# A change to a kernel

A Trainium2 kernel in raw Bass. Each change is traced through the code before it is run; then its result is given, and at the end why.

## The inputs

From the reference program:

~~~python
kernel_name = 'mk_seq_postln_d1_jaxref_r8_4b2c8f'
~~~

The reference program's inputs, by name, type and shape:

~~~text
L0_attn_hidden: float32 [4, 1024, 128]
L0_attn_norm1_w: float32 [128]
L0_attn_norm2_w: float32 [128]
L0_attn_g_wq: float32 [128, 128]
L0_attn_g_kv_down: float32 [128, 32]
L0_attn_g_k_up: float32 [32, 32]
L0_attn_g_v_up: float32 [32, 32]
L0_attn_g_wo: float32 [128, 128]
L0_attn_l_wq: float32 [128, 128]
L0_attn_l_wk: float32 [128, 32]
L0_attn_l_wv: float32 [128, 32]
L0_attn_l_wo: float32 [128, 128]
L0_ffn_sg_w: float32 [256, 128]
L0_ffn_su_w: float32 [256, 128]
L0_ffn_sd_w: float32 [128, 256]
L0_ffn_router_w: float32 [8, 128]
L0_ffn_routing_bias: float32 [8]
L0_ffn_wg: float32 [8, 256, 128]
L0_ffn_wu: float32 [8, 256, 128]
L0_ffn_wd: float32 [8, 128, 256]
~~~

## The kernel

This version passes the check below. Parts that the changes do not touch are left out, as marked.

~~~python
import math
from contextlib import ExitStack
import concourse.bass as bass
from concourse import mybir
F32 = mybir.dt.float32
U32 = mybir.dt.uint32
F16 = mybir.dt.float16
ALU = mybir.AluOpType
ACT = mybir.ActivationFunctionType
AX = mybir.AxisListType
P = 128
D = 128
# ... lines 13 to 19 left out
TILES = B * TPB
WINDOW = 32
CT = 4
CN = CT * P
CHUNKS = TILES // CT
# ... lines 25 to 38 left out
def nth(steps, name):
    return steps.index(name) + 1
# ... lines 41 to 76 left out
LATE = CHUNKS - 2
# ... lines 78 to 84 left out
CHOOSE = [(17, 'choose_exp'), (18, 'choose', 'prob'), (20, 'choose', 'first'), (22, 'choose', 'second'), (23, 'choose', 'third'), (26, 'choose_rank'), (25, 'choose', 'weights'), (29, 'choose', 'totals'), (29, 'choose', 'scan'), (32, 'choose', 'slots'), (34, 'choose', 'slot1'), (36, 'choose', 'slot2'), (42, 'choose', 'blocks'), (46, 'choose', 'ends'), (51, 'choose', 'starts'), (54, 'choose', 'past'), (58, 'choose', 'rows'), (63, 'choose', 'experts')]
# ... lines 86 to 88 left out
SECOND_INSIDE = [(15, 'choose_exp'), (17, 'choose', 'prob'), (18, 'choose', 'first'), (20, 'choose', 'second'), (21, 'choose', 'third'), (25, 'choose', 'weights'), (25, 'choose_rank'), (33, 'choose', 'totals'), (33, 'choose', 'scan'), (35, 'choose', 'slots'), (35, 'choose', 'slot1'), (36, 'choose', 'slot2')]
# ... lines 90 to 92 left out
P_DVE = [["one_plus", "prob", "top1", "is1", "place1", "first1", "mark", "pick1", "others",
# ... lines 94 to 98 left out
         *(f"ends{n}" for n in END_SHIFTS[part]), "start", "gap", "jump", "past", "leap", "block", "place", "row",
# ... lines 100 to 137 left out
FILLED = {0: (1, 0), 1: (1, 1), 3: (2, 0)}
FILL_PAIRS = [c * CT // 2 + pair for c in FILLED for pair in range(CT // 2)]
# ... lines 140 to 144 left out
class Steps:
    def __init__(self, engine, steps, semaphore, value):
        self.engine, self.steps, self.semaphore, self.value = engine, steps, semaphore, value
    def __call__(self, name, instruction, *operands):
        before = self.value(nth(self.steps, name) - 1)
        if not isinstance(before, int) or before:
            self.engine.wait_ge(self.semaphore, before)
        instruction(*operands).then_inc(self.semaphore, 1)
def picked(part, name):
    return nth(P_DVE[part], name)
def choice_tiles(sb):
    most, positions, entries = max(SHARE_TILES), max(SHARE_POSITIONS), max(LISTS)
    v = {n: sb(f"route_{n}", [P, most, EXPERTS]) for n in
         ("prob", "is_", "place", "pick1", "others", "pick2", "picks", "slot")}
# ... lines 159 to 162 left out
    v.update(over=sb("over", [P, EXPERTS, TILES]), base=sb("base", [P, EXPERTS]), avail=sb("avail", [P, EXPERTS]),
             early=sb("early", [P, EXPERTS]), early_left=sb("early_left", [P, EXPERTS]), taken=sb("taken", [P, entries + 1]),
             start=sb("start", [P, entries + 1]), jump=sb("jump", [P, entries]), clipped=sb("clipped", [P, entries + 1]),
             block=sb("block", [P, positions]), expert=sb("expert", [P, POSITIONS]))
    return v
def choose(dve, st, v, part, p_dve, ranked, stage):
    step = Steps(dve, P_DVE[part], p_dve, lambda n: n)
# ... lines 170 to 174 left out
    prob, is_, place, pick1, others, pick2, picks, slot = (
        v[n][:, 0:tiles, :] for n in ("prob", "is_", "place", "pick1", "others", "pick2", "picks", "slot"))
# ... lines 177 to 180 left out
    index, marked, table, base = st["index"], st["marked"], st["table"], v["base"]
# ... lines 182 to 192 left out
    if stage == "prob":
# ... lines 194 to 196 left out
    if stage == "first":
        step("is1", dve.tensor_tensor, is_, prob, wide(top1), ALU.is_equal)
        step("place1", dve.tensor_tensor, place, is_, per_tile(rank), ALU.mult)
        step("first1", dve.tensor_reduce, first, place, AX.X, ALU.max)
        step("mark", dve.tensor_scalar, marked[:, of_part, FIRST_EXPERT], first, -1.0, float(EXPERTS + 1), ALU.mult,
             ALU.add)
        step("pick1", dve.tensor_tensor, pick1, place, wide(first), ALU.is_equal)
    if stage == "second":
        step("others", dve.scalar_tensor_tensor, others, pick1, -4.0, prob, ALU.mult, ALU.add)
        step("top2", dve.tensor_reduce, top2, others, AX.X, ALU.max)
        step("is2", dve.tensor_tensor, is_, others, wide(top2), ALU.is_equal)
        step("place2", dve.tensor_tensor, place, is_, per_tile(rank), ALU.mult)
    if stage == "third":
        step("first2", dve.tensor_reduce, first, place, AX.X, ALU.max)
        step("pick2", dve.tensor_tensor, pick2, place, wide(first), ALU.is_equal)
        step("picks", dve.tensor_tensor, picks, pick1, pick2, ALU.add)
    if stage == "totals":
        step("totals", dve.tensor_copy, scan[0][:, SCAN:SCAN + tiles, :], ranked[1])
        step("earlier", dve.tensor_copy, slot, ranked[0])
    if stage == "scan":
        for n, shift in enumerate(SHIFTS[part]):
            step(f"scan{shift}", dve.tensor_tensor, scan[(n + 1) % 2][:, SCAN:SCAN + tiles, :],
                 scan[n % 2][:, SCAN:SCAN + tiles, :], scan[n % 2][:, SCAN - shift:SCAN - shift + tiles, :], ALU.add)
    if stage == "slots":
# ... lines 221 to 223 left out
    if stage == "slot1":
        step("chosen1", dve.tensor_tensor, is_, slot, pick1, ALU.mult)
        step("slot1", dve.tensor_reduce, slot1, is_, AX.X, ALU.add)
        step("chosen2", dve.tensor_tensor, is_, slot, pick2, ALU.mult)
        step("slot2", dve.tensor_reduce, slot2, is_, AX.X, ALU.add)
    if stage == "slot2":
        step("index1", dve.tensor_copy, index[:, of_part, 0], slot1)
        step("index2", dve.tensor_copy, index[:, of_part, 1], slot2)
    if stage == "blocks":
# ... lines 233 to 248 left out
    if stage == "ends":
        for n, shift in enumerate(END_SHIFTS[part]):
            step(f"ends{shift}", dve.tensor_tensor, ends[(n + 1) % 2][:, ENDS:ENDS + entries],
                 ends[n % 2][:, ENDS:ENDS + entries], ends[n % 2][:, ENDS - shift:ENDS - shift + entries], ALU.add)
    if stage == "starts":
# ... lines 254 to 257 left out
    if stage == "past":
        step("past", dve.tensor_tensor, past, per_entry(st["numbers"][:, 0:positions], entries),
             per_position(cum[:, ENDS:ENDS + entries], entries), ALU.is_ge)
        step("leap", dve.tensor_tensor, past, past, per_position(jump[:, 0:entries], entries), ALU.mult)
        step("block", dve.tensor_reduce, block, past, AX.X, ALU.add)
    if stage == "rows":
        step("place", dve.scalar_tensor_tensor, block, block, start[:, 0:1], st["numbers"][:, 0:positions], ALU.add, ALU.add)
        step("row", dve.tensor_scalar, st["row_table"][:, of_stage], block, float(P), None, ALU.mult)
        step("owners", dve.tensor_tensor, owners, per_entry(block, EXPERTS), per_position(st["regions"], EXPERTS), ALU.is_ge)
    if stage == "experts":
        step("expert", dve.tensor_reduce, expert, owners, AX.X, ALU.add)
        step("weights_at", dve.tensor_scalar, expert, expert, float(EXPERTS - 1), 1.0, ALU.min, ALU.add)
        step("table", dve.tensor_scalar, table[:, of_stage], expert, float(WEIGHTS), None, ALU.mult)
# ... lines 271 to 279 left out
    if stage == "weights":
        step("total", dve.tensor_tensor, total, top1, top2, ALU.add)
        step("inverse", dve.reciprocal, total, total)
        step("weight2", dve.tensor_tensor, marked[:, of_part, WEIGHT], top2, total, ALU.mult)
        step("gain", dve.tensor_tensor, top1, top1, top2, ALU.subtract)
        step("weight1", dve.tensor_tensor, marked[:, of_part, GAIN_AT], top1, total, ALU.mult)
def slot_order():
    order, step, local = [], FIRST_STEP, iter((1, b, qt) for b in range(B) for qt in range(TPB))
# ... lines 288 to 312 left out
def attention_layers(nc, st):
# ... lines 314 to 322 left out
    for n, (tile, kt, pair, step) in enumerate(order):
# ... lines 324 to 365 left out
    before = {}
    for q in sorted(range(QTILES), key=first_weighed.get):
        before[q] = next((p for p in sorted(range(QTILES), key=first_weighed.get, reverse=True)
                          if bank_of[p] == bank_of[q] and first_weighed[p] < first_weighed[q]), None)
# ... lines 370 to 378 left out
        return PREPARE_SMALL if chunk in SMALL else PREPARE_FIRST if chunk == (0, 0, CT) else PREPARE_LOCAL if chunk[0] else PREPARE
    def stages_beside(starts, route_starts=()):
        beside = {}
        for k, start in enumerate(route_starts):
            for when, *stage in ROUTE + (INSIDE[chosen_after[k]] if k in chosen_after else []):
                beside.setdefault(start + when, []).append((ROUTED[k], *stage))
        for chunk, start in zip(CHUNK_ORDER, starts):
            for when, *stage in table_of(chunk):
                if stage[0] in ("send_values", "spread_keys") and not chunk[0]:
                    continue
                beside.setdefault(start + when, []).append((chunk, *stage))
        return beside
    def banks_of(starts, route_starts=()):
        bank_for, free_from, beside = {}, [min(starts)] * SIDES, stages_beside(starts, route_starts)
        start_of = dict(zip(CHUNK_ORDER, starts)) | dict(zip(ROUTED, route_starts))
        moved_at = [{tuple(stage): when for when, *stage in PREPARE + ROUTE + (INSIDE[chosen_after[k]] if k in chosen_after else [])}
                    for k in range(LATE)]
        for s in sorted(beside):
            for chunk, *stage in beside[s]:
                if stage[0] not in SIDE_MOVES:
                    continue
                bank = free_from.index(min(free_from))
# ... lines 401 to 403 left out
                moved = (SIDE_MOVES[stage[0]], *(("totals",) if stage[0] == "choose_rank" else stage[1:]))
                of_table = moved_at[k] if chunk[0] == 2 else {tuple(stage): when for when, *stage in table_of(chunk)}
                free_from[bank] = start_of[chunk] + of_table[moved] + 1
                bank_for[chunk, *stage] = bank
# ... lines 408 to 417 left out
    for chunk, start in zip(CHUNK_ORDER, starts):
# ... lines 419 to 428 left out
    for first, entries in ((starts[-1], FILL), (slot_step[N - LAST_LOCALS], FILL_END)):
        for when, *stage in entries:
            fills.setdefault(first + when, []).append(stage)
# ... lines 432 to 435 left out
    with ExitStack() as ctx:
# ... lines 437 to 440 left out
        def sem(name):
            return ctx.enter_context(nc.semaphore(name))
# ... lines 443 to 447 left out
        on = sb("on", [P, P // VW, REP, HD])
# ... lines 449 to 472 left out
        mean, rstd, spare = (sb(n, [P, CT]) for n in ("mean", "rstd", "spare"))
# ... lines 474 to 484 left out
        fill_gates, fill_silus, fill_ups, fill_hiddens, fill_downs, fill_moves, fill_adds = (
            sem(n) for n in ("fill_gates", "fill_silus", "fill_ups", "fill_hiddens", "fill_downs", "fill_moves", "fill_adds"))
        by_head = pairs[:].rearrange("p t s g i d -> p (t s g) i d")
        scored, exped, shut, banded, weighed = (sem(n) for n in ("scored", "exped", "shut", "banded", "weighed"))
        sums_turned, inverses, heads_ready, heads_turned, y_ready, added = (
            sem(n) for n in ("sums_turned", "inverses", "heads_ready", "heads_turned", "y_ready", "added"))
        squared, summed, logged, inverted = (sem(n) for n in ("squared", "summed", "logged", "inverted"))
        xn_ready, xt_turned, xt_ready, projected, rope, roped_ready = (
            sem(n) for n in ("xn_ready", "xt_turned", "xt_ready", "projected", "rope", "roped_ready"))
        head_squared, head_logged, head_inverted, norm, split, paired, turned, parts_out = (
            sem(n) for n in ("head_squared", "head_logged", "head_inverted", "norm", "split", "paired",
                             "turned", "parts_out"))
        values_out, keys_out = (sem(n) for n in ("values_out", "keys_out"))
        rows_cleared = sem("rows_cleared")
        r_loaded, r_dve, r_powered, r_turned, r_moved, r_logits, route_made = (
            sem(n) for n in ("r_loaded", "r_dve", "r_powered", "r_turned", "r_moved", "r_logits",
                             "route_made"))
        p_dve, p_exped, p_ranked = (st[n] for n in ("p_dve", "p_exped", "p_ranked"))
        R_STEPS = (["sum"] + [f"stats{t}" for t in range(CT)] + [f"moments{t}" for t in range(CT)]
                   + ["var_eps"] + [f"token{t}" for t in range(CT)] + ["logit"])
        TOKEN = f"token{CT - 1}"
        values_zeroed, blocks_zeroed, values_cleared, band_made, cleared = (
            sem(n) for n in ("values_zeroed", "blocks_zeroed", "values_cleared", "band_made", "cleared"))
        def after(engine, semaphore, value):
            if value > 0:
                engine.wait_ge(semaphore, value)
        def rope_value(k, h, name):
            return (halves_before[k] + h) * len(ROPE) + nth(ROPE, name)
        def norm_value(k, name):
            return k * len(NORM) + nth(NORM, name)
# ... lines 515 to 518 left out
        def turn_value(k, j):
            return turns_before(k) + (TURNS - 1, 0, 1).index(j) + 1
        def route_value(k, name):
            return k * len(R_STEPS) + nth(R_STEPS, name)
        def side_route(chunk):
            return ps_p[bank_for[chunk, "route_turn"]][:]
        def routed_tokens(k):
            if k not in FILLED:
                return r_tokens[:]
            b, half_of = FILLED[k]
# ... lines 529 to 557 left out
        def at_every_step(attend, stages):
            for s in STEPS_ALL:
                for part, place in zip(attend, PLACES):
                    part(s)
                    for chunk, name, *where in beside.get(s + place, []):
# ... lines 563 to 569 left out
        def _(sp):
# ... lines 571 to 592 left out
            def load_routed(k):
                after(sp, r_dve, route_value(k - 1, "sum"))
# ... lines 595 to 608 left out
        def _(pool):
# ... lines 610 to 612 left out
            def square(chunk, k):
# ... lines 614 to 620 left out
                after(pool, summed, SUM * (k - 1) + 1)
                pool.tensor_tensor(sq[:, 0:size_of(chunk), :], x[:, tiles_of(chunk), :], x[:, tiles_of(chunk), :], ALU.mult
                                   ).then_inc(squared, 1)
                issued(squared, k + 1)
            def scale(chunk, k):
                pool.wait_ge(summed, SUM * (k + 1))
                after(pool, xt_turned, k)
                n = size_of(chunk)
                pool.tensor_tensor(xn[:, 0:n, :], x[:, tiles_of(chunk), :], rstd[:, 0:n].unsqueeze(2).to_broadcast([P, n, D]),
                                   ALU.mult).then_inc(xn_ready, 1)
                issued(xn_ready, k + 1)
            def add(chunk, k):
                cols = slice(0, size_of(chunk) * QK)
                pool.wait_ge(rope, rope_value(k, last_half(chunk), "sine_odd"))
                after(pool, norm, norm_value(k - 1, "normed"))
                pool.tensor_tensor(roped[:, cols], roped[:, cols], tsin[:, cols], ALU.add).then_inc(roped_ready, 1)
                issued(roped_ready, k + 1)
            def square_heads(chunk, k):
                pool.wait_ge(roped_ready, k + 1)
                after(pool, split, SPLITS * k)
                cols = slice(0, size_of(chunk) * QK)
                pool.tensor_tensor(sqh[:, cols], roped[:, cols], roped[:, cols], ALU.mult).then_inc(head_squared, 1)
# ... lines 643 to 652 left out
            def spread_keys(chunk, k):
# ... lines 654 to 658 left out
                for part in range(FINAL):
                    after(pool, st["dispatched"][part], sent[part])
# ... lines 661 to 719 left out
            def route_power(chunk, k):
                pool.wait_ge(r_dve, route_value(k, "var_eps"))
                pool.tensor_tensor(r_rstd[:], r_rstd[:], half[:, 0:CT], ALU.pow).then_inc(r_powered, 1)
                issued(r_powered, k + 1)
            def send(chunk, k, i):
# ... lines 725 to 731 left out
                pool.indirect_dma_start(
                    st["x_rows"], bass.IndirectOffsetOnAxis(ap=st["index"][:, t, n:n + 1], axis=0), st["marked"][:, t, :], None
                ).then_inc(st["dispatched"][part], 16)
                sent[part] = 16 * (i + 1)
            def fill_hidden(n):
                pool.wait_ge(fill_silus, n + 1)
                pool.wait_ge(fill_ups, n + 1)
                after(pool, fill_downs, n - FILL_BUFFERS + 1)
                if not n:
                    pool.wait_ge(weighed, batch_weighed(1, 2))
                pool.tensor_tensor(fill_hidden_to[n % FILL_BUFFERS], fill_up_to[n % FILL_BUFFERS], fill_gated_to[n % FILL_BUFFERS],
                                   ALU.mult).then_inc(fill_hiddens, 1)
# ... lines 744 to 769 left out
        def _(act):
            def invert(chunk, k):
                act.wait_ge(summed, SUM * k + 2)
                after(act, xn_ready, k)
                of = slice(0, size_of(chunk))
                act.activation(rstd[:, of], mean[:, of], ACT.Ln).then_inc(logged, 1)
                act.wait_ge(logged, k + 1)
                act.activation(rstd[:, of], rstd[:, of], ACT.Exp, scale=-0.5).then_inc(inverted, 1)
# ... lines 778 to 801 left out
            def route_move(chunk, k):
                act.wait_ge(r_turned, k + 1)
                if k in FILLED:
                    act.wait_ge(weighed, batch_weighed(0, FILLED[k][0]))
                else:
                    after(act, r_logits, k)
# ... lines 808 to 812 left out
            def fill_gated(n):
# ... lines 814 to 816 left out
                after(act, fill_hiddens, n - FILL_BUFFERS + 1)
# ... lines 818 to 829 left out
        def _(dve):
            def refine(value, of, spare, semaphore, done, gain=1.0):
                steps = [(dve.tensor_tensor, spare, value, value, ALU.mult),
                         (dve.tensor_tensor, spare, spare, of, ALU.mult),
                         (dve.tensor_scalar, spare, spare, -0.5 * gain, 1.5 * gain, ALU.mult, ALU.add),
                         (dve.tensor_tensor, value, value, spare, ALU.mult)]
# ... lines 836 to 839 left out
            def sum_squares(chunk, k):
# ... lines 841 to 844 left out
                dve.tensor_scalar(mean[:, of], mean[:, of], 1.0 / D, RMS_EPS, ALU.mult, ALU.add).then_inc(summed, 1)
            def refine_tokens(chunk, k):
                dve.wait_ge(inverted, k + 1)
                of = slice(0, size_of(chunk))
                refine(rstd[:, of], mean[:, of], spare[:, of], summed, SUM * k + 2)
            def move_tokens(chunk, k):
# ... lines 851 to 855 left out
                after(dve, projected, halves_before[k])
                cols = slice(0, size_of(chunk) * P)
                dve.tensor_scalar(xt[:, cols], side_tokens(chunk)[:, cols], st["norm_w"][chunk[0]][:], None, ALU.mult
                                  ).then_inc(xt_ready, 1)
            def rotate(chunk, k, h):
# ... lines 861 to 864 left out
                after(dve, norm, norm_value(k - 1, "normed"))
# ... lines 866 to 872 left out
                dve.tensor_tensor(roped[:, cols].rearrange("p (t h d) -> p t h d", t=n, d=HD),
                                  pq.rearrange("p t (h d) -> p t h d", d=HD), cs, ALU.mult).then_inc(rope, 1)
                out = tsin[:, cols].rearrange("p (t h i two) -> p t h i two", t=n, i=HD // 2, two=2)
                sn = sin[:, tile:tile + n, :].rearrange("p t (i two) -> p t i two", two=2)
                for to in range(2):
                    dve.tensor_tensor(out[:, :, :, :, to], half[:, :, :, :, 1 - to],
                                      sn[:, :, :, to].unsqueeze(2).to_broadcast([P, n, QK // HD, HD // 2]),
                                      ALU.mult).then_inc(rope, 1)
                values = side_projected(chunk, h)[:, 0:n, QK:PROJ]
                if layer:
                    after(dve, values_out, VALUES_SENT * local_number[chunk])
# ... lines 884 to 891 left out
            def sum_heads(chunk, k):
# ... lines 893 to 896 left out
                dve.tensor_scalar(hs[:, of], hs[:, of], 1.0 / HD, RMS_EPS, ALU.mult, ALU.add).then_inc(norm, 1)
            def normalise(chunk, k):
# ... lines 899 to 903 left out
                dve.tensor_tensor(heads(sqh[:, cols]), heads(roped[:, cols]),
                                  hi[:, 0:n].unsqueeze(2).to_broadcast([P, n, HD]),
                                  ALU.mult).then_inc(norm, 1)
            def split_heads(chunk, k):
                dve.wait_ge(norm, norm_value(k, "normed"))
                after(dve, turned, turns_before(k))
# ... lines 910 to 914 left out
            def move_parts(chunk, k, j):
# ... lines 916 to 919 left out
                if j == TURNS - 1:
                    if layer:
                        after(dve, keys_out, GROUPS * local_number[chunk])
# ... lines 923 to 927 left out
            def turn_sums(q):
                dve.wait_ge(weighed, tile_weighed[q])
                after(dve, heads_ready, q)
                dve.transpose(sums[:].rearrange("p r b v -> p (r b v)"), sums_bank(q).rearrange("p r q -> p (r q)")
                              ).then_inc(sums_turned, 1)
            def heads_of(q):
# ... lines 934 to 937 left out
                after(dve, heads_turned, q)
                dve.tensor_tensor(on[:].rearrange("p b r d -> p r b d"), sums[:, :, :, 0:HD],
                                  inverse.unsqueeze(3).to_broadcast([P, REP, P // VW, HD]),
                                  ALU.mult).then_inc(heads_ready, 1)
                dve.wait_ge(heads_ready, q + 1)
                after(dve, y_ready, q - 1)
# ... lines 944 to 949 left out
            def band_of(n):
# ... lines 951 to 953 left out
                dve.tensor_tensor(probs_at(n, 0, SLOT_COLS), probs_at(n, 0, SLOT_COLS), band[:], ALU.mult
# ... lines 955 to 966 left out
            def route_step(k):
                return Steps(dve, R_STEPS, r_dve, lambda n, k=k: k * len(R_STEPS) + n)
# ... lines 969 to 977 left out
            def route_moments(chunk, k):
                for t in range(CT):
                    route_step(k)(f"moments{t}", dve.bn_aggr, r_moments[:, t, :], r_stats[:, t, :])
                route_step(k)("var_eps", dve.tensor_scalar, r_rstd[:], r_moments[:, :, 1], LN_EPS, None, ALU.add)
            def route_token(chunk, k):
                dve.wait_ge(r_powered, k + 1)
                for t in range(CT):
                    of = x[:, tiles_of(chunk).start + t, :]
                    route_step(k)(f"token{t}", dve.tensor_scalar, of, of, r_moments[:, t, 0:1], r_rstd[:, t:t + 1],
                                  ALU.subtract, ALU.mult)
# ... lines 988 to 995 left out
            def choose_stage(chunk, k, stage):
                part = chosen_after[k]
                if stage == "prob":
                    dve.wait_ge(p_exped[part], 1)
                if stage == "totals":
                    dve.wait_ge(p_ranked[part], 1)
                    dve.wait_ge(route_made, ROUTE_MADE)
                ranked = [side_ranks(chunk)[:, n] for n in range(2)] if stage == "totals" else None
                choose(dve, st, choice, part, p_dve[part], ranked, stage)
# ... lines 1005 to 1010 left out
        def _(pe):
            side_free = [None] * SIDES
            open_tiles = []
            def warm(*place):
                products, bank = WARM.get(place, (0, None))
# ... lines 1016 to 1084 left out
            def score(n):
# ... lines 1086 to 1093 left out
                after(pe, exped, n - RING_SLOTS + 1)
# ... lines 1095 to 1157 left out
            def fill_gate(n):
# ... lines 1159 to 1161 left out
                after(pe, fill_ups, n - RING_SLOTS + 1)
# ... lines 1163 to 1166 left out
            def fill_down(n):
# ... lines 1168 to 1171 left out
                after(pe, fill_moves, n - 1)
# ... lines 1173 to 1188 left out
            at_every_step((attend_scores, attend_heads, attend_sums), {"turn_tokens": turn_tokens, "project": project_tokens,
                                   "turn_parts": turn_parts, "route_turn": route_turn, "route_logits": route_logits,
                                   "choose_rank": choose_rank, "fill_gate": fill_gate, "fill_down": fill_down})
PAIRS = POSITIONS // 2
SHARE_PAIRS = tuple(end // 2 for end in SHARE_ENDS)
EARLY_PAIRS = -(-EARLY_POSITIONS // 2)
RING = 8
GROUP = 4
SHARED_FIRST = [8, 9, 10, 11]
SHARED_LAST = [j for j in range(TILES // 2) if j not in SHARED_FIRST + FILL_PAIRS]
SEQUENCE = ([("shared", j) for j in SHARED_FIRST] + [("routed", m) for m in range(PAIRS)] + [("shared", j) for j in SHARED_LAST])
ROUTED_AT = {m: n for n, (kind, m) in enumerate(SEQUENCE) if kind == "routed"}
SHARED_AT = {j: n for n, (kind, j) in enumerate(SEQUENCE) if kind == "shared"}
MARKED_AT = {ROUTED_AT[m] + 2: m // GROUP for m in range(0, PAIRS, GROUP)}
LATE_BEGIN = 0
LATE_MOMENTS = 2
LATE_SHIFT = 4
LATE_TOKENS = {5: (0, 2), 6: (2, 5), 7: (5, 8)}
LATE_TURNS = (8, 9)
LOGITS_AT = 10
LATE_EXP_AT = 10
FINAL_SENDS = 9
PICK_AT = {1: {'blocks': 5, 'ends': 7, 'starts': 7, 'past': 7, 'rows': 8, 'experts': 8}, 2: {'prob': 10, 'first': 10, 'second': 11, 'third': 11, 'weights': 11, 'totals': 12, 'scan': 12, 'slots': 12, 'slot1': 13, 'slot2': 13, 'blocks': 14, 'ends': 14, 'starts': 16, 'past': 19, 'rows': 20, 'experts': 20}}
TURN_AT = {c: SHARED_AT[c * CT // 2] - 3 if c * CT // 2 in SHARED_LAST else SHARED_FIRST.index(c * CT // 2) // 2 - 1
           for c in range(LATE) if c not in FILLED} | {c: LATE_TURNS[c - LATE] for c in range(LATE, CHUNKS)}
GATHERED_AT = {0: 34, 1: 36, 3: 38, 2: 40, 6: 45, 4: 46, 7: 47, 5: 49}
LAST = 2
IN_TIME = [f for f, when in GATHERED_AT.items() if f not in FILLED and when <= SHARED_AT[2 * f] + LAST]
END_AT = {f: SHARED_AT[2 * f + 1] + LAST if f in IN_TIME else when + 1 for f, when in GATHERED_AT.items()}
# ... lines 1218 to 1223 stand in the diff
    x, ident, weights, choice = (st[k] for k in ("x", "ident", "weights", "choice"))
    index, table, x_rows, dispatched = (st[k] for k in ("index", "table", "x_rows", "dispatched"))
    late = slice(LATE * CT, CHUNKS * CT)
    MARKS = ["is_first", "to_row", "gain", "weight"]
    END = (["first", "second"] + [f"{name}{t}" for pair in range(CT // 2) for name in ("stats", "moments")
                                  for t in range(2 * pair, 2 * pair + 2)] + ["var_eps", "shift"])
    LATE_TILES = (CHUNKS - LATE) * CT
    LATE_STEPS = (["sum"] + [f"stats{t}" for t in range(LATE_TILES)] + [f"moments{t}" for t in range(LATE_TILES)]
                  + ["var_eps", "shift", "logit"])
    with ExitStack() as ctx:
        def sb(name, shape, dt=F32):
            return ctx.enter_context(nc.sbuf_tensor(name, shape, dt))
        def ps(name, shape, dt=F32):
            return ctx.enter_context(nc.psum_tensor(name, shape, dt))
        def sem(name):
            return ctx.enter_context(nc.semaphore(name))
        x_in = sb("x_in", [P, LATE_TILES, D])
        choice["past"] = sb("past", [P, SHARE_POSITIONS[FINAL] * LISTS[FINAL]])
        tokens_t = sb("tokens_t", [P, TILES, P])
        acc = sb("acc", [P, TILES, D])
        rows = sb("rows", [P, RING, 2, ROW])
        rows_t = [sb(f"rows_t{p}", [P, 2, P]) for p in range(2)]
        gated = [sb(f"gated{p}", [P, 2, FF]) for p in range(2)]
        hidden = [sb(f"hidden{p}", [P, 2, FF]) for p in range(2)]
        hidden_t = [sb(f"hidden_t{p}", [P, 2, 2, P]) for p in range(2)]
        y = [sb(f"y{m}", [P, 2, D]) for m in range(PAIRS)]
        to_row, of_weight = sb("to_row", [P, PAIRS, 2], U32), sb("of_weight", [P, PAIRS, 2])
        is_first = sb("is_first", [P, GROUP, 2])
        chosen_y = [sb(f"chosen_y{f}", [P, CT, 2, D]) for f in range(CHUNKS)]
        result = [sb(f"result{p}", [P, CT, D]) for p in range(RESULTS)]
        stats = [sb(f"stats{f}", [P, CT, 6]) for f in range(CHUNKS)]
        moments = [sb(f"moments{f}", [P, CT, 2]) for f in range(CHUNKS)]
        rstd, shift = ([sb(f"{n}{f}", [P, CT]) for f in range(CHUNKS)] for n in ("rstd", "shift"))
        l_stats, l_moments = sb("l_stats", [P, LATE_TILES, 6]), sb("l_moments", [P, LATE_TILES, 2])
        l_rstd, l_shift = (sb(n, [P, LATE_TILES]) for n in ("l_rstd", "l_shift"))
        y_rows = nc.dram_tensor("y_rows", [2 * TILES * P + 2 * EXPERTS * P, D], F32).ap()
        ps_gu = [ps(f"ps_gu{p}", [P, 2, 2 * FF]) for p in range(2)]
        ps_h = ps("ps_h", [P, 2, 2, P])
        ps_y = ps("ps_y", [P, 2, D])
        ps_x = ps("ps_x", [P, CT, P])
        ps_r = ps("ps_r", [P, 3, SHARE_TILES[FINAL], EXPERTS])
        x_loaded, l_dve, l_powered, l_tokens, l_logits = (
            sem(n) for n in ("x_loaded", "l_dve", "l_powered", "l_tokens", "l_logits"))
        p_dve, p_exped, p_ranked = (st[n] for n in ("p_dve", "p_exped", "p_ranked"))
        rows_loaded = [sem(f"rows_loaded{p}") for p in range(RING)]
        marks_read = sem("marks_read")
        y_sent = [sem(f"y_sent{half}") for half in range(2)]
        rows_turned, rows_moved, tokens_turned, tokens_moved = (
            sem(n) for n in ("rows_turned", "rows_moved", "tokens_turned", "tokens_moved"))
        gates, silus, hiddens, h_turned, h_moved, downs, y_out = (
# ... lines 1274 to 1285 stand in the diff
            return int(m >= EARLY_PAIRS)
        def chunk(c):
            return slice(c * CT, (c + 1) * CT)
        def routed(n):
            return SEQUENCE[n][0] == "routed"
        def routed_before(n):
            return sum(kind == "routed" for kind, _ in SEQUENCE[:max(n, 0)])
        def gate(n):
            return ps_gu[n % 2][:, :, 0:FF] if routed(n) else ps_gu[n % 2][:, 0].rearrange("p (t f) -> p t f", f=FF)
        def up(n):
            return ps_gu[n % 2][:, :, FF:] if routed(n) else ps_gu[n % 2][:, 1].rearrange("p (t f) -> p t f", f=FF)
        def beside(n):
            return n > ROUTED_AT[PAIRS - 1] and n % 2 == 1
        def y_of(n):
            return ps_h[:].rearrange("p f t n -> p (f t n)")[:, 0:2 * D].rearrange("p (t d) -> p t d", d=D) if beside(n) else ps_y[:]
        def y_before(n):
            return max([k for k in range(n) if beside(k) == beside(n)], default=-1)
        def turned_at(step):
            return [c for c, when in TURN_AT.items() if when == step]
        TURNED = sorted(TURN_AT, key=TURN_AT.get)
        block = ctx.enter_context(nc.Block())
        @block.sync
        def _(sp):
            sp.dma_start(x_in[:], st["hidden_tiles"][:, late, :]).then_inc(x_loaded, 16)
            def load_chosen(half):
                sp.wait_ge(y_sent[half], 16 * 2 * (PAIRS - EARLY_PAIRS if half else EARLY_PAIRS))
                for f in [f for f in GATHERED_AT if (f >= SHARE_CHUNKS[0]) == bool(half)]:
                    of = y_rows[2 * f * CN:2 * (f + 1) * CN, :].rearrange("(t p k) d -> p t k d", p=P, k=2)
                    sp.dma_start(chosen_y[f][:], of).then_inc(chosen[f], 16)
            row_at = [sp.alloc_register(f"row{k}") for k in range(2 * GROUP)]
            for m in range(PAIRS):
                if m % GROUP == 0:
                    after(sp, p_dve[part_of(m)], picked(part_of(m), "row"))
                    sp.load(row_at, st["row_table"][0:1, 2 * m:2 * (m + GROUP)])
                    first_rows = [sp.snap(r, min_val=0, max_val=(X_BLOCKS - 1) * P) for r in row_at]
                if m == 0 or m in SHARE_PAIRS:
                    sp.wait_ge(dispatched[part_of(m)], 16 * 2 * SHARE_TILES[part_of(m)])
                after(sp, rows_turned, m - RING + 1)
                after(sp, marks_read, len(MARKS) * ((m - RING) // GROUP + 1))
                for t in range(2):
                    sp.dma_start(rows[:, m % RING, t, :], x_rows[bass.ds(first_rows[2 * (m % GROUP) + t], P), :]
                                 ).then_inc(rows_loaded[m % RING], 16)
                if m == FINALS_AFTER:
                    load_chosen(0)
            load_chosen(1)
            for p in range(RESULTS):
                sp.wait_ge(out_stored[p], 16 * CHUNKS // RESULTS)
        @block.gpsimd
        def _(pool):
            def late_power():
                pool.wait_ge(l_dve, nth(LATE_STEPS, "var_eps"))
                pool.tensor_tensor(l_rstd[:], l_rstd[:], st["half"][:], ALU.pow).then_inc(l_powered, 1)
            def dispatch():
                pool.wait_ge(p_dve[FINAL], picked(FINAL, "index2"))
                pool.wait_ge(l_tokens, LATE_TILES)
                for t in range(SHARE_FIRST[FINAL], TILES):
                    for k in range(2):
                        pool.indirect_dma_start(
                            x_rows, bass.IndirectOffsetOnAxis(ap=index[:, t, k:k + 1], axis=0), st["marked"][:, t, :], None
                        ).then_inc(dispatched[FINAL], 16)
            def send_y(m):
                pool.wait_ge(y_out, ROUTED_AT[m] + 1)
                for t in range(2):
                    pool.indirect_dma_start(
# ... lines 1350 to 1357 stand in the diff
                    pool.indirect_dma_start(
                        x_rows, bass.IndirectOffsetOnAxis(ap=index[:, t, k:k + 1], axis=0), st["marked"][:, t, :], None
                    ).then_inc(dispatched[1], 16)
            dispatch_rest()
            late_power()
            for m in range(PAIRS):
                if m == FINAL_SENDS:
                    dispatch()
                if m in POWER_BEFORE:
                    power(POWER_BEFORE[m])
# ... lines 1368 to 1373 stand in the diff
            def silu(n):
                act.wait_ge(gates, n + 1)
                after(act, hiddens, n - 1)
                act.activation(gated[n % 2][:], gate(n), ACT.Silu).then_inc(silus, 1)
            def move_rows(m):
                act.wait_ge(rows_turned, m + 1)
                after(act, gates, ROUTED_AT[m] - 1)
                act.activation(rows_t[m % 2][:], ps_x[:, 0:2, :], ACT.Copy).then_inc(rows_moved, 1)
            def move_tokens(c):
                act.wait_ge(tokens_turned, TURNED.index(c) + 1)
                act.activation(tokens_t[:, chunk(c), :], ps_x[:], ACT.Copy).then_inc(tokens_moved, 1)
            def move_hidden(n):
                act.wait_ge(h_turned, SEQUENCE[n][1] + 1)
                after(act, downs, n - 1)
# ... lines 1388 to 1401 stand in the diff
                act.wait_ge(l_dve, nth(LATE_STEPS, "shift"))
                for t in range(begin, end):
                    of = x[:, LATE * CT + t, :]
                    act.activation(of, of, ACT.Identity, bias=l_shift[:, t:t + 1], scale=l_rstd[:, t:t + 1]).then_inc(l_tokens, 1)
            for c in turned_at(-1):
                move_tokens(c)
            for step in STEPS:
                if step < len(SEQUENCE):
                    silu(step)
                    if step + 1 < len(SEQUENCE) and routed(step + 1):
                        move_rows(SEQUENCE[step + 1][1])
                if 0 <= step - 1 < len(SEQUENCE) and routed(step - 1):
                    move_hidden(step - 1)
                if step in LATE_TOKENS:
                    late_tokens(*LATE_TOKENS[step])
                for c in turned_at(step):
                    move_tokens(c)
                if step == LATE_EXP_AT:
                    act.wait_ge(l_dve, nth(LATE_STEPS, "logit"))
                    act.activation(choice["logits"][FINAL][:], choice["logits"][FINAL][:], ACT.Exp, scale=-1.0).then_inc(p_exped[FINAL], 1)
                for f in [f for f, when in END_AT.items() if when + END_STEPS[f] == step]:
                    normed(f)
                    store_result(f)
        @block.vector
        def _(dve):
# ... lines 1427 to 1433 stand in the diff
                    step(f"stats{t}", dve.bn_stats, stats[f][:, t, :], acc[:, f * CT + t, :])
                for t in range(2 * pair, 2 * pair + 2):
                    step(f"moments{t}", dve.bn_aggr, moments[f][:, t, :], stats[f][:, t, :])
            def multiply(n):
                dve.wait_ge(silus, n + 1)
                if routed(n):
                    after(dve, h_turned, routed_before(n - 1))
                    to = hidden[n % 2][:]
                else:
                    after(dve, downs, n - 1)
                    to = hidden_t[n % 2][:].rearrange("p f t n -> p f (t n)")
                dve.tensor_tensor(to, up(n), gated[n % 2][:], ALU.mult).then_inc(hiddens, 1)
            def move_y(n):
                dve.wait_ge(downs, n + 1)
                kind, m = SEQUENCE[n]
                if kind == "routed":
                    dve.wait_ge(marks_read, len(MARKS) * (m // GROUP + 1))
                    dve.tensor_tensor(y[m][:], y_of(n), of_weight[:, m, :].unsqueeze(2).to_broadcast([P, 2, D]), ALU.mult
                                      ).then_inc(y_out, 1)
                    return
                c = m * 2 // CT
                if c in IN_TIME:
                    dve.wait_ge(f_dve[c], nth(END, "second"))
                base = acc if c in IN_TIME else x
                pair = slice(2 * m, 2 * m + 2)
                dve.tensor_tensor(acc[:, pair, :], base[:, pair, :], y_of(n), ALU.add).then_inc(y_out, 1)
                if c in IN_TIME:
                    dve.wait_ge(y_out, n + 1)
                    end_pair(c, m % 2)
            def read_marks(g):
                pairs = slice(g * GROUP, (g + 1) * GROUP)
                step = Steps(dve, MARKS, marks_read, lambda n: g * len(MARKS) + n)
                for m in range(g * GROUP, (g + 1) * GROUP):
                    dve.wait_ge(rows_loaded[m % RING], 32 * (m // RING + 1))
                if g * GROUP in SHARE_PAIRS:
                    part = part_of(g * GROUP)
                    dve.wait_ge(p_dve[part], picked(part, "weights_at"))
                of = rows[:, g * GROUP % RING:g * GROUP % RING + GROUP, :, :]
                step("is_first", dve.tensor_tensor, is_first[:], of[:, :, :, FIRST_EXPERT],
                     choice["expert"][:, 2 * g * GROUP:2 * (g + 1) * GROUP].rearrange("p (m t) -> p m t", t=2), ALU.is_equal)
                step("to_row", dve.scalar_tensor_tensor, to_row[:, pairs, :], is_first[:], -1.0, of[:, :, :, TO_ROW], ALU.mult,
                     ALU.add)
                step("gain", dve.tensor_tensor, is_first[:], is_first[:], of[:, :, :, GAIN_AT], ALU.mult)
# ... lines 1477 to 1488 stand in the diff
                if n in MARKED_AT:
                    read_marks(MARKED_AT[n])
                if 0 <= n - LAST < len(SEQUENCE):
                    move_y(n - LAST)
                if n == LATE_BEGIN:
                    dve.wait_ge(x_loaded, 16)
                    late_step()("sum", dve.tensor_tensor, x[:, late, :], x[:, late, :], x_in[:], ALU.add)
                    for t in range(LATE_TILES):
                        late_step()(f"stats{t}", dve.bn_stats, l_stats[:, t, :], x[:, LATE * CT + t, :])
                if n == LATE_MOMENTS:
                    for t in range(LATE_TILES):
                        late_step()(f"moments{t}", dve.bn_aggr, l_moments[:, t, :], l_stats[:, t, :])
                    late_step()("var_eps", dve.tensor_scalar, l_rstd[:], l_moments[:, :, 1], LN_EPS, None, ALU.add)
                if n == LATE_SHIFT:
                    dve.wait_ge(l_powered, 1)
                    late_step()("shift", dve.scalar_tensor_tensor, l_shift[:], l_moments[:, :, 0], -1.0, l_rstd[:], ALU.mult, ALU.mult)
                if n == LOGITS_AT:
                    dve.wait_ge(l_logits, 1)
                    late_step()("logit", dve.tensor_tensor, choice["logits"][FINAL][:], ps_r[:, 0],
                                st["bias"][:].unsqueeze(1).to_broadcast([P, LATE_TILES, EXPERTS]), ALU.add)
                for part, stage in [(part, stage) for part, at in PICK_AT.items() for stage, when in at.items() if when == n]:
                    if stage == "prob":
                        dve.wait_ge(p_exped[part], 1)
                    if stage == "totals":
                        dve.wait_ge(p_ranked[part], 1)
                    choose(dve, st, choice, part, p_dve[part], [ps_r[:, 1 + k] for k in range(2)], stage)
                for f in [f for f, when in GATHERED_AT.items() if when == n]:
                    combine(f, n)
                for f in [f for f, when in END_AT.items() if when == n]:
                    if f not in IN_TIME:
                        for pair in range(CT // 2):
                            end_pair(f, pair)
                    end_step(f)("var_eps", dve.tensor_scalar, rstd[f][:], moments[f][:, :, 1], LN_EPS, None, ALU.add)
                for f in [f for f, when in END_AT.items() if when + END_STEPS[f] - 1 == n]:
# ... lines 1523 to 1528 stand in the diff
            weights_at, side_moved = {}, {}
            def side_free():
                for semaphore, value in side_moved.values():
                    pe.wait_ge(semaphore, value)
            def load_weights(m):
                if m in SHARE_PAIRS:
                    pe.wait_ge(p_dve[part_of(m)], picked(part_of(m), "table"))
                of = ahead[m // GROUP % 2]
                pe.load(of, table[0:1, 2 * m:2 * (m + GROUP)])
                for k in range(GROUP):
                    weights_at[m + k] = [pe.snap(r, min_val=0, max_val=EXPERTS * WEIGHTS) for r in of[2 * k:2 * k + 2]]
            def gate_up(n):
                kind, m = SEQUENCE[n]
                if kind == "routed":
                    pe.wait_ge(rows_moved, m + 1)
                else:
                    pe.wait_ge(tokens_moved, TURNED.index(2 * m // CT) + 1)
                after(pe, hiddens, n - 1)
                if kind == "routed":
                    for t, e in enumerate(weights_at[m]):
                        last = pe.matmul(ps_gu[n % 2][:, t, :], rows_t[m % 2][:, t, :], weights[:, bass.ds(e, 2 * FF)],
                                         start=True, stop=True)
                else:
                    for f in range(2 * FF // P):
                        last = pe.matmul(ps_gu[n % 2][:, f // 2, f % 2 * 2 * P:(f % 2 + 1) * 2 * P],
                                         weights[:, f * P:(f + 1) * P], tokens_t[:, 2 * m:2 * m + 2, :], start=True, stop=True)
                last.then_inc(gates, 1)
            def turn_hidden(n):
                pe.wait_ge(hiddens, n + 1)
                after(pe, h_moved, SEQUENCE[n][1])
# ... lines 1559 to 1569 left out
            def turn_tokens(c):
                side_free()
                side_moved["tokens"] = (tokens_moved, TURNED.index(c) + 1)
# ... lines 1573 to 1575 left out
            def down(n):
# ... lines 1577 to 1581 left out
                after(pe, y_out, y_before(n) + 1)
# ... lines 1583 to 1594 left out
            for n in STEPS:
# ... lines 1596 to 1608 left out
                if n == LOGITS_AT:
                    pe.wait_ge(tokens_moved, TURNED.index(CHUNKS - 1) + 1)
# ... lines 1611 to 1620 left out
def setup_phase(nc, ins, st):
    with ExitStack() as ctx:
# ... lines 1623 to 1634 left out
        second = [
# ... lines 1636 to 1642 left out
        def _(sp):
# ... lines 1644 to 1647 left out
            for to, of in second:
# ... lines 1649 to 1673 left out
def program(nc, ins, out):
    with ExitStack() as ctx:
# ... lines 1676 to 1689 left out
        st.update(
# ... lines 1691 to 1696 left out
            x=st["marked"][:, :, 0:D], ids=sb("ids", [P, TILES]), index=sb("index", [P, TILES, 2], U32),
            table=sb("table", [P, POSITIONS], U32), row_table=sb("row_table", [P, POSITIONS], U32), earlier=sb("earlier", [P, P]), ones=sb("ones", [P, P]),
            dispatched=[ctx.enter_context(nc.semaphore(f"dispatched{part}")) for part in range(SHARES)],
            x_rows=nc.dram_tensor("x_rows", [X_BLOCKS * P, ROW], F32).ap(),
# ... lines 1701 to 1707 left out
        st.update(rank=views["rank"], numbers=views["numbers"], regions=views["regions"], first_slots=views["first_slots"],
                  origins=[views["origins"], views["origins_twice"]],
                  multiples=views["multiples"].rearrange("p (e m) -> p e m", e=EXPERTS))
# ... lines 1711 to 1726 left out
def kernel(**inputs):
# ... lines 1728 to 1763 left out
    return run_bass_kernel_spmd(nc, [arrays], core_ids=[0]).results[0]["out"]
~~~

## The check

Each version is built for the chip and then run in the instruction-level simulator with its race detector on. The run must end, and the outputs must be finite and agree with the reference within bounds. A version can fail by a data race, a semaphore race, a deadlock, NaN or inf, wrong values, a read of memory that it has not written, or a refusal by the build. The simulator fills memory that was never written with NaN and refuses most reads of bytes that still belong to an earlier tile.

## Change 1, to the kernel above

~~~diff
--- before.py
+++ after.py
@@ -1218,6 +1218,8 @@
 END_STEPS = {f: 6 if f in FILLED else 2 for f in END_AT}
 POWER_BEFORE = {END_AT[f] - SHARED_AT[SHARED_FIRST[-1]] - LAST: f for f in FILLED}
 FINALS_AFTER = PAIRS - 1
+JOINED_LAST = 3
+DVE_TILES = 2
 RESULTS = 4
 STEPS = range(0, len(SEQUENCE) + 7)
 def expert_phase(nc, ins, out, st):
@@ -1274,12 +1276,16 @@
             sem(n) for n in ("gates", "silus", "hiddens", "h_turned", "h_moved", "downs", "y_out"))
         chosen = [sem(f"chosen{f}") for f in range(CHUNKS)]
         f_dve = [sem(f"f_dve{f}") for f in range(CHUNKS)]
+        y_joined, by_vector = sem("y_joined"), sem("by_vector")
         f_rstd, f_result, out_stored = sem("f_rstd"), sem("f_result"), [sem(f"out_stored{p}") for p in range(RESULTS)]
         results = sorted(END_AT, key=END_AT.get)
         powers = results
+        joined = [f for f in results if f not in IN_TIME and f not in FILLED][-JOINED_LAST:]
         def after(engine, semaphore, value):
             if value > 0:
                 engine.wait_ge(semaphore, value)
+        def end_of(f):
+            return [stage for stage in END if stage != "second" or f not in joined]
         def part_of(m):
             return sum(m >= end for end in SHARE_PAIRS)
         def half_of(m):
@@ -1350,8 +1356,11 @@
                         y_rows, bass.IndirectOffsetOnAxis(ap=to_row[:, m, t:t + 1], axis=0), y[m][:, t, :], None
                     ).then_inc(y_sent[half_of(m)], 16)
             def power(f):
-                pool.wait_ge(f_dve[f], nth(END, "var_eps"))
+                pool.wait_ge(f_dve[f], nth(end_of(f), "var_eps"))
                 pool.tensor_tensor(rstd[f][:], rstd[f][:], st["half"][:, 0:CT], ALU.pow).then_inc(f_rstd, 1)
+            def join(f):
+                pool.wait_ge(chosen[f], 16)
+                pool.tensor_tensor(chosen_y[f][:, :, 0, :], chosen_y[f][:, :, 0, :], chosen_y[f][:, :, 1, :], ALU.add).then_inc(y_joined, 1)
             def dispatch_rest():
                 for i in range(SENT_INSIDE, 2 * SHARE_TILES[1]):
                     t, k = SHARE_FIRST[1] + i // 2, i % 2
@@ -1368,6 +1377,10 @@
                 send_y(m)
             for f in results:
                 if f not in FILLED:
+                    following = results[results.index(f) + 1:results.index(f) + 2]
+                    for late in following:
+                        if late in joined:
+                            join(late)
                     power(f)
         @block.scalar
         def _(act):
@@ -1388,14 +1401,16 @@
                 act.activation(hidden_t[n % 2][:], ps_h[:], ACT.Copy).then_inc(h_moved, 1)
             def store_result(f):
                 place = results.index(f)
-                act.wait_ge(f_result, CT * (place + 1))
+                act.wait_ge(f_result, CT * (place + 1) - (DVE_TILES if f == results[-1] else 0))
+                if f == results[-1]:
+                    act.wait_ge(by_vector, DVE_TILES)
                 act.dma_start(out.rearrange("b (t p) d -> p (b t) d", p=P)[:, chunk(f), :], result[place % RESULTS][:]
                               ).then_inc(out_stored[place % RESULTS], 16)
             def normed(f):
                 place = results.index(f)
-                act.wait_ge(f_dve[f], nth(END, "shift"))
+                act.wait_ge(f_dve[f], nth(end_of(f), "shift"))
                 after(act, out_stored[place % RESULTS], 16 * (place // RESULTS))
-                for t in range(CT):
+                for t in range(CT - DVE_TILES if f == results[-1] else CT):
                     act.activation(result[place % RESULTS][:, t, :], acc[:, f * CT + t, :], ACT.Identity, bias=shift[f][:, t:t + 1],
                                    scale=rstd[f][:, t:t + 1]).then_inc(f_result, 1)
             def late_tokens(begin, end):
@@ -1427,7 +1442,7 @@
             def late_step():
                 return Steps(dve, LATE_STEPS, l_dve, lambda n: n)
             def end_step(f):
-                return Steps(dve, END, f_dve[f], lambda n: n)
+                return Steps(dve, end_of(f), f_dve[f], lambda n: n)
             def end_pair(f, pair):
                 step = end_step(f)
                 for t in range(2 * pair, 2 * pair + 2):
@@ -1477,12 +1492,16 @@
                 step("weight", dve.tensor_tensor, of_weight[:, pairs, :], is_first[:], of[:, :, :, WEIGHT], ALU.add)
             def combine(f, n):
                 step = end_step(f)
-                dve.wait_ge(chosen[f], 16)
+                if f in joined:
+                    dve.wait_ge(y_joined, joined.index(f) + 1)
+                else:
+                    dve.wait_ge(chosen[f], 16)
                 if f not in IN_TIME and f not in FILLED:
                     dve.wait_ge(y_out, SHARED_AT[2 * f + 1] + 1)
                 step("first", dve.tensor_tensor, acc[:, chunk(f), :], (x if f in IN_TIME or f in FILLED else acc)[:, chunk(f), :],
                      chosen_y[f][:, :, 0, :], ALU.add)
-                step("second", dve.tensor_tensor, acc[:, chunk(f), :], acc[:, chunk(f), :], chosen_y[f][:, :, 1, :], ALU.add)
+                if f not in joined:
+                    step("second", dve.tensor_tensor, acc[:, chunk(f), :], acc[:, chunk(f), :], chosen_y[f][:, :, 1, :], ALU.add)
             for n in STEPS:
                 if n < len(SEQUENCE):
                     multiply(n)
@@ -1523,6 +1542,13 @@
                     dve.wait_ge(f_rstd, powers.index(f) + 1)
                     end_step(f)("shift", dve.scalar_tensor_tensor, shift[f][:], moments[f][:, :, 0], -1.0, rstd[f][:], ALU.mult,
                                 ALU.mult)
+                    if f == results[-1]:
+                        place = results.index(f)
+                        dve.wait_ge(f_dve[f], nth(end_of(f), "shift"))
+                        after(dve, out_stored[place % RESULTS], 16 * (place // RESULTS))
+                        for t in range(CT - DVE_TILES, CT):
+                            dve.tensor_scalar(result[place % RESULTS][:, t, :], acc[:, f * CT + t, :], rstd[f][:, t:t + 1],
+                                              shift[f][:, t:t + 1], ALU.mult, ALU.add).then_inc(by_vector, 1)
         @block.tensor
         def _(pe):
             ahead = [[pe.alloc_register(f"ahead{s}_{k}") for k in range(2 * GROUP)] for s in range(2)]
~~~

### Trace

1. The hunks in order:
 - Constants `JOINED_LAST = 3` and `DVE_TILES = 2`.
 - Semaphores `y_joined` and `by_vector`; the list `joined`; the helper `end_of(f)`, which is `END` without "second" for joined chunks.
 - `power` waits on `f_dve[f]` at a position in `end_of(f)`. New `join(f)` on GpSimd adds the two halves of `chosen_y[f]` in place and increments `y_joined`.
 - GpSimd's tail loop issues `join(late)` before `power(f)`, for the chunk after f.
 - `store_result` and `normed` on ScalarE drop the last two tiles of the last chunk, and `store_result` adds a wait on `by_vector`.
 - `end_step` uses `end_of(f)`.
 - `combine` waits on `y_joined` for joined chunks and skips "second".
 - After the last chunk's "shift", VectorE writes two tiles of `result[place % RESULTS]` and increments `by_vector`.

2. Sizes. `GATHERED_AT` has keys 0 to 7 and `chosen_y` is indexed by all of them, so CHUNKS is 8 and TILES is 32. `SHARED_LAST` is then [4, 5, 12, 13, 14, 15], so `SEQUENCE` has 4 + PAIRS + 6 entries. The line for POSITIONS is left out. `POWER_BEFORE` has keys 35-5=30, 32 and 34, which must lie in `range(PAIRS)`, and groups are of 4, so PAIRS is at least 36. `STEPS` is `range(0, PAIRS + 17)`, which for 36 ends at step 52. The last normalise, END_AT[5]+2 = 52, fits it exactly. PAIRS = 36 is taken, and 40 is looked at in step 10.

3. Lists for PAIRS = 36. Shared pairs 4, 5, 12, 13, 14, 15 stand at 40 to 45. Chunk 2: 40 <= 42, in time. Chunk 6: 45 <= 44 is false. Chunk 7: 47 <= 46 is false. Chunks 4 and 5 have pairs 8 to 11 at places 0 to 3, so they are not in time. END_AT is 0:35, 1:37, 3:39, 2:43, 6:46, 4:47, 7:48, 5:50. `results` is [0, 1, 3, 2, 6, 4, 7, 5] and `joined` is [4, 7, 5].

4. Is every joined chunk joined once, in the order the waits count? The tail loop runs f = 2 (following 6, not joined; power 2), f = 6 (join 4; power 6), f = 4 (join 7; power 4), f = 7 (join 5; power 7), f = 5 (power 5). `y_joined` goes 1, 2, 3 for 4, 7, 5, and `joined.index(f) + 1` is 1, 2, 3. They match. The powers still run in the order of `results`, so `powers.index(f) + 1` holds.

5. Can GpSimd and VectorE lock each other? GpSimd program order is power 2, join 4, power 6, join 7, power 4, join 5, power 7, power 5. VectorE:
 - n=43 gives var_eps of 2, and n=44 waits `f_rstd` 4, from power 2. No join stands before that.
 - n=46: combine 4 waits `y_joined` 1. Join 4 needs power 2 (done) and `chosen[4]`. Then var_eps of 6.
 - n=47: combine 7 waits `y_joined` 2, behind power 6, which needs var_eps of 6 from n=46. Then var_eps of 4 and shift of 6.
 - n=48: var_eps of 7; shift of 4 waits `f_rstd` 6, from power 4 after join 7. Its var_eps came at 47.
 - n=49: combine 5 waits `y_joined` 3, from join 5 after power 4. Shift of 7 waits power 7, whose var_eps came at 48.
 - n=50 var_eps of 5, n=51 shift of 5 on power 5.
 Each wait looks backward in both programs. `chosen[f]` comes from SP's `load_chosen`, which needs `y_sent`, and all `send_y` precede the tail loop. The last `send_y(35)` needs `y_out` 40, from VectorE at n=41, before any joined wait. No cycle is found.

6. Does the shortened step list count rightly? For chunk 5, "first" is 1, "stats0" is 2, and `Steps` waits for nth-1, so stats0 waits `f_dve[5]` >= 1, after "first" finished. `power` and `normed` use `end_of(f)`. The remaining `nth(END, "second")` in `move_y` is under `if c in IN_TIME`, and only chunk 2 is there, not joined. The counts agree.

7. Is the in-place join safe? `join` waits `chosen[f]` 16, the full count of the single DMA that fills `chosen_y[f]`; the Trainium skill's DMA page says the full 16 means the data landed. VectorE reads half 0 only after `y_joined`, an increment on the add itself. Half 1 is read by GpSimd alone. Output equals the first input element for element. Operands are fp32 SBUF, [128, 4, 128], legal on GpSimd. VectorE's wait on `y_out` for `SHARED_AT[2 * f + 1] + 1` remains, so `acc` is ready.

8. ScalarE and VectorE on `result[3]`. Chunk 5 has place 7, buffer 3. VectorE waits `out_stored[3]` for 16*(7//4) = 16, the store of place 3, chunk 2. ScalarE issues that at step 45; its shift came at VectorE n=44, so the n=51 wait is met. That store followed ScalarE's `f_result` 16, so the earlier writes and the DMA read are both ordered before VectorE's writes. ScalarE writes tiles 0 and 1, VectorE 2 and 3: disjoint. The last store waits `f_result` 32-2 = 30, and ScalarE makes 7*4+2 = 30; it waits `by_vector` 2, and VectorE makes 2. Could the second DMA on `out_stored[3]` meet VectorE's wait for 16? It is issued only after `by_vector` 2, hence after that wait. SP's final 32 stands.

9. VectorE's operands: `shift` is closed by the wait on `nth(end_of(f), "shift")`, `rstd` by `f_rstd`, `acc` by the later `f_dve[5]` waits. The formula `acc * rstd + shift` is what ScalarE's Identity with scale and bias computes. Both [P,1] scalars are fp32. The two instructions are independent. The regrouped sum changes rounding only.

10. With PAIRS = 40, chunks 2, 6 and 7 would be in time, `joined` would be [4, 5], `results` [0, 1, 3, 2, 4, 6, 5, 7]; joins 4 and 5 would precede power 2 and power 6, each before its combine is needed. Space: no tensor is added. Two semaphores are added to roughly sixty visible in this phase, against the 256 on the core, of which some are reserved.

11. Weighing: no fault was found. The riskiest new access is VectorE's write of `result[3]` tiles 2 and 3, closed by `after(dve, out_stored[place % RESULTS], ...)` before it and `act.wait_ge(by_vector, DVE_TILES)` after it. The forecast is that the version passes; the remaining doubt lies in left-out lines such as POSITIONS.

Verdict before the run: it passes the check (chance of passing: 91 in 100).

### Result

The version passed the check.

## Why change 1 passed

A near version failed with a semaphore race:

~~~text
SemaphoreRace: DVE (I-9753) increments semaphore 219:f_result from 29 to 30 and is not ordered after Activation (I-8942)'s wait for it >= 20, which can be met by Activation (I-8937) (incremented it to 17), Activation (I-8938) (incremented it to 18), Activation (I-8939) (incremented it to 19), Activation (I-8940) (incremented it to 20) and also by Activation (I-8937) (incremented it to 17), Activation (I-8938) (incremented it to 18), Activation (I-8939) (incremented it to 19) and this update: on hardware the wait may pass after either.
~~~

From that version to this one:

~~~diff
--- before.py
+++ after.py
@@ -1277,5 +1277,5 @@
         chosen = [sem(f"chosen{f}") for f in range(CHUNKS)]
         f_dve = [sem(f"f_dve{f}") for f in range(CHUNKS)]
-        y_joined = sem("y_joined")
+        y_joined, by_vector = sem("y_joined"), sem("by_vector")
         f_rstd, f_result, out_stored = sem("f_rstd"), sem("f_result"), [sem(f"out_stored{p}") for p in range(RESULTS)]
         results = sorted(END_AT, key=END_AT.get)
@@ -1402,5 +1402,7 @@
             def store_result(f):
                 place = results.index(f)
-                act.wait_ge(f_result, CT * (place + 1))
+                act.wait_ge(f_result, CT * (place + 1) - (DVE_TILES if f == results[-1] else 0))
+                if f == results[-1]:
+                    act.wait_ge(by_vector, DVE_TILES)
                 act.dma_start(out.rearrange("b (t p) d -> p (b t) d", p=P)[:, chunk(f), :], result[place % RESULTS][:]
                               ).then_inc(out_stored[place % RESULTS], 16)
@@ -1547,5 +1549,5 @@
                         for t in range(CT - DVE_TILES, CT):
                             dve.tensor_scalar(result[place % RESULTS][:, t, :], acc[:, f * CT + t, :], rstd[f][:, t:t + 1],
-                                              shift[f][:, t:t + 1], ALU.mult, ALU.add).then_inc(f_result, 1)
+                                              shift[f][:, t:t + 1], ALU.mult, ALU.add).then_inc(by_vector, 1)
         @block.tensor
         def _(pe):
~~~

The easiest place to break is the last chunk's split: VectorE writes two tiles of `result`, and ScalarE must store them only after both engines finish. The kernel counts VectorE's part apart, with `.then_inc(by_vector, 1)`, and the store waits `act.wait_ge(by_vector, DVE_TILES)` next to a `f_result` wait lowered by `DVE_TILES`. Each semaphore then has one incrementing engine. ScalarE makes 7*4+2 = 30 on `f_result` and VectorE 2 on `by_vector`, so neither wait can be met by the other engine.

The near version put VectorE's increments on `f_result`. The message names ScalarE's wait for >= 20, the store at place 4. VectorE's increment could stand in for ScalarE's fourth (17, 18, 19 plus this one). VectorE's own gate does not prevent that: `after(dve, out_stored[place % RESULTS], ...)` waits for the store at place 3, which follows the wait for 16 and says nothing about the wait for 20. The shift and `f_rstd` waits do not order VectorE behind ScalarE's wait either. That store could have left before one `result` tile was written (not run).

The deciding rule is this: an increment that a `wait_ge` did not count, but that could stand in for one that it counted, must be ordered after that wait, or after the increments that the wait counted.

On a chip. No chip run of this version is shown, and a pass in the simulator leaves that open.

The trace in hindsight. The forecast was right. Step 8 decided it: 30 on `f_result` from ScalarE alone, 2 on `by_vector` from VectorE alone, and the `out_stored[3]` wait before the overwrite. It did not ask whether VectorE's increments could meet an earlier ScalarE wait, which is the near version's fault; its separate counts close that all the same. Steps 2, 3 and 5 rest on PAIRS = 36, taken because the POSITIONS line is left out; the recount gives the same `results`, and step 10's order for 40 also recounts. The pass settles the doubts over a GpSimd and VectorE cycle and over room for two more semaphores. Step 10's rough sixty is a count for one phase.

To carry over. When part of an engine's work moves to a second engine, check whether the moved increments can help meet any earlier wait on the same semaphore. A separate semaphore for the moved part, with both waits before the consumer, closes it here.
